# A change to a kernel

A Trainium2 kernel in raw Bass. Each change is traced through the code before it is run; then its result is given, and at the end why.

## The inputs

The reference program's inputs, by name, type and shape:

~~~text
L0_attn_base: bfloat16 [8, 512, 256]
L0_attn_Wq: bfloat16 [256, 256]
L0_attn_bq: bfloat16 [256]
L0_attn_Wk: bfloat16 [256, 256]
L0_attn_bk: bfloat16 [256]
L0_attn_Wv: bfloat16 [256, 256]
L0_attn_bv: bfloat16 [256]
L0_attn_Wo: bfloat16 [256, 256]
L0_attn_bo: bfloat16 [256]
L0_ffn_gate_w: float32 [8, 256]
L0_ffn_gate_b: float32 [8]
L0_ffn_w1: bfloat16 [8, 176, 256]
L0_ffn_w2: bfloat16 [8, 256, 176]
L0_ffn_w3: bfloat16 [8, 176, 256]
L0_ffn_sw1: bfloat16 [176, 256]
L0_ffn_sw2: bfloat16 [256, 176]
L0_ffn_sw3: bfloat16 [176, 256]
L1_attn_W_in: float32 [1280, 256]
L1_attn_W_dt: float32 [512, 128]
L1_attn_b_dt: float32 [512]
L1_attn_conv_w: float32 [512, 1, 4]
L1_attn_conv_b: float32 [512]
L1_attn_A_log: float32 [512, 16]
L1_attn_D_param: float32 [512]
L1_attn_W_out: float32 [256, 512]
L1_ffn_W_fc: float32 [1024, 256]
L1_ffn_W_proj: float32 [256, 1024]
~~~

## The kernel

This version passes the check below. Parts that the changes do not touch are left out, as marked.

~~~python
from contextlib import ExitStack
import concourse.bass as bass
from concourse import mybir
F32 = mybir.dt.float32
BF16 = mybir.dt.bfloat16
ALU = mybir.AluOpType
ACT = mybir.ActivationFunctionType
AX = mybir.AxisListType
P = 128
NBATCH = 8
T = 512
NT = T // P
D = 256
KD = D // P
HEADS = 2
ATTN_SCALE = 0.08837890625
NEXP = 8
# ... lines 18 to 23 left out
DIN = 512
CT = DIN // P
NST = 16
NXB = 4
PE_PART = 2
POOL_STATES = (0, 2)
TAPS = 4
FF = 1024
FM = FF // P
GROUP = 64
PER = 64
FPER = 2 * PER
BPER = 3 * PER
# ... lines 37 to 40 left out
ZC, XC, BC, CC, DC = 0, 512, 1024, 1088, 1600
WCOLS = 1728
class Seq:
    def __init__(self, n, reg=None, unit=PER):
        self.n, self.reg, self.par, self.unit = n, reg, n % 2, unit
    def count(self, per, c):
        if self.reg is None:
            return self.n * per + c
        return (self.reg if per == self.unit else self.reg * (per // self.unit)) + (self.n * per + c)
def is_seq(s, n):
    return s.reg is None and s.n == n
def wait(eng, sem, value):
    if not (isinstance(value, int) and value <= 0):
        eng.wait_ge(sem, value)
def counted(eng, value):
# ... lines 56 to 64 stand in the diff
         [("G", (site, "root"))], [("V", (site, "center"))], [("V", (site, "inverse"))], [("V", (site, "divide"))]]
    if add:
        r.append([(add, (site, "add"))])
# ... lines 68 to 75 left out
    for at, rounds in lists:
        for k, rnd in enumerate(rounds):
            out[at + k] = out[at + k] + rnd
    return out
def front_rounds():
# ... lines 81 to 96 left out
    gate += [[("G", ("gate_root", t))] for t in range(NT)]
    gate += [[("V", "gate_bias")], [("V", "gate_gt")], [("V", "gate_eq")], [("V", "gate_low")], [("V", "gate_or")],
             [("V", "gate_rank")], [("V", "gate_pick")], [("V", "cw_hi")], [("V", "cw_rest")], [("V", "cw_mid")],
             [("V", "cw_lo")], [("P", "cw_turn")], [("A", "cw_turned")]]
# ... lines 101 to 107 stand in the diff
    c_work = pipelined([("P", "c"), ("A", "c_out"), ("S", "c_store")], CT)
    x_work = pipelined([("P", "x"), ("A", "x_out"), ("V", "conv"), ("A", "x_tanh"), ("V", "u", 3)], CT)
    r += side_by_side((0, b_work), (1, c_work), (3, x_work))
    r += pipelined([("P", "d", 0), ("A", "d_abs", 1), ("A", "d_exp", 2), ("V", "d_round", 3), ("V", "d_fix", 4),
                    ("A", "d_log", 5), ("V", "d_sum", 6), ("G", "delta", 7), ("G", "du", 8)], CT)
# ... lines 113 to 128 stand in the diff
        r += [[(e, (n, w))] for e, n in (("S", "load"), ("V", "cast"), ("V", "abs"), ("V", "sum"), ("V", "mean"),
                                         ("V", "clip"), ("V", "above"), ("V", "below"), ("V", "plus"), ("V", "minus"),
                                         ("V", "sign"), ("V", "scale"), ("P", "turn"), ("A", "turned"))]
    return r
FRONT, BACK, QUANT, GATE = front_rounds(), back_rounds(), quant_rounds(), gate_rounds()
COST = {
    "x_turn": 8, "x_turned": 13, "qk": 12, "v": 12, "qk_out": 13, "v_out": 12, "scores": 7, "raw": 13, "exp": 14,
    "turn": 8, "turned": 13, "pv": 12, "pv_out": 8, "wo": 12, "wo_out": 12, "y_turn": 8, "y_turned": 13, "gate": 15,
# ... lines 137 to 144 stand in the diff
OWN = 3
def cost(rnd):
# ... lines 147 to 150 left out
def place_of(rounds, step):
    return next(k for k, rnd in enumerate(rounds) if any(st == step for _, st in rnd))
def places(rounds):
    at = {}
# ... lines 155 to 160 left out
def sandwich(nc, base, wqT, bq, wkT, b_k, wvT, bv, woT, bo, gateT, gate_b, w1T, w3T, w2T, winT, wdtT, b_dt,
# ... lines 162 to 164 left out
    with ctx:
        def sb(name, shape, dt=F32):
            return ctx.enter_context(nc.sbuf_tensor(name, shape, dt))
        def sem(name):
            return ctx.enter_context(nc.semaphore(name))
        wq, wk, wv, wo = (sb(n, [P, KD, D], BF16) for n in ("wq", "wk", "wv", "wo"))
        bqk = sb("bqk", [P, 2, HEADS], BF16)
        bqk_f = sb("bqk_f", [P, 2, HEADS])
        bvo = sb("bvo", [P, 2, D], BF16)
        wg_f = sb("wg_f", [P, KD, NEXP])
        wg_r = sb("wg_r", [P, KD, NEXP])
        wg = sb("wg", [P, KD, 3, NEXP], BF16)
# ... lines 177 to 179 left out
        win = sb("win", [P, KD, 3, WCOLS], BF16)
        wdt = sb("wdt", [P, DIN])
        wout = sb("wout", [P, CT, D])
        fcT = sb("fcT", [P, KD, FF])
        pjT = sb("pjT", [P, FM, D])
        idf = sb("idf", [P, P])
        idb = sb("idb", [P, P], BF16)
# ... lines 187 to 189 left out
        b2 = sb("b2", [P, CT])
        cw4 = sb("cw4", [P, CT, TAPS])
        cb = sb("cb", [P, CT])
        a_neg = sb("a_neg", [P, CT, NST])
        a_in = sb("a_in", [P, CT, NST])
        dpar = sb("dpar", [P, CT])
# ... lines 196 to 199 left out
        xn = sb("xn", [P, NT, D], BF16)
        xT = sb("xT", [P, KD, T], BF16)
        x1 = sb("x1", [P, NT, D], BF16)
        x2 = sb("x2", [P, 2, NT, D], BF16)
        hT = sb("hT", [P, 2, KD, T], BF16)
        b_rows = sb("b_rows", [P, 2, 2, T], BF16)
        u, delta, du = (sb(n, [P, CT + 1, T]) for n in ("u", "delta", "du"))
        NCB, NDA, NDB, NS, NP, NQS = 2, 4, 2, 3, 3, 2
# ... lines 208 to 214 left out
        yd = sb("yd", [P, CT, T])
        arena = sb("arena", [P, 8704])
        def view(at, shape, dt=F32):
            n = 1
            for s in shape:
                n *= s
            words = n if dt == F32 else n // 2
            v = arena[:, at:at + words]
            if dt != F32:
                v = v.bitcast(dt)
            if len(shape) == 1:
                return v
            names = "abcd"[:len(shape)]
            return v.rearrange(f"p ({' '.join(names)}) -> p {' '.join(names)}", **dict(zip(names[1:], shape[1:])))
# ... lines 229 to 249 left out
        tn = view(0, [NT, D])
        x3 = view(1024, [NT, D])
# ... lines 252 to 255 left out
        zs = view(1280, [CT, T])
        st_f = view(0, [2048])
        st_b = view(2048, [2048], BF16)
# ... lines 259 to 270 stand in the diff
        esb = sb("esb", [P, 4, 2], BF16)
        hf4 = sb("hf4", [P, NT])
# ... lines 273 to 279 left out
        rms_e, rms_r, r2, o_v, o_s = (sb(f"rm{i}", [P, NT]) for i in range(5))
# ... lines 281 to 284 left out
        ps_x = ctx.enter_context(nc.psum_tensor("ps_x", [P, 5, T], F32))
        def xb(i):
            return ps_x[:, i, :].bitcast(BF16)
        front = {e: sem(f"front_{n}_done") for e, n in zip("PAVG", ("pe", "act", "dve", "pool"))}
        back = {e: sem(f"back_{n}_done") for e, n in zip("PAVG", ("pe", "act", "dve", "pool"))}
        x_loaded = sem("x_loaded")
        c_stored = [sem(f"c_stored{i}") for i in range(2)]
        out_stored = sem("out_stored")
        b_spread = sem("b_spread")
        driven = sem("driven")
        decayed = sem("decayed")
        scanned = sem("scanned")
        multiplied = sem("multiplied")
        pool_multiplied = sem("pool_multiplied")
        summed = sem("summed")
        reduced = sem("reduced")
        y_taken = sem("y_taken")
        c_spread = [sem(f"c_spread{i}") for i in range(4)]
        weighted = sem("weighted")
        tapped = sem("tapped")
        w_first = sem("w_first")
        w_moe = sem("w_moe")
        w_ssm = sem("w_ssm")
        w_in = sem("w_in")
        w_ffn = sem("w_ffn")
# ... lines 310 to 315 stand in the diff
        def fr(s, e, step):
            return s.count(FPER, FRONT_AT[e][step])
        def bk(s, e, step):
            return s.count(BPER, BACK_AT[e][step])
        def slot(s, ct):
            return ct if ct < CT - 1 else CT - 1 + s.par
        def last_inc(at, e, step, ins, sems, per):
            n = len(at[e])
            ins.then_inc(sems[e], per - n + 1 if at[e][step] == n else 1)
        def f_done(e, step, ins):
# ... lines 326 to 333 stand in the diff
            for t in range(NT):
                ins = nc.vector.bn_aggr(mv[site][:, t, :], st6[site][:, t, :])
            return ins
        def norm_eps(site):
# ... lines 338 to 348 stand in the diff
                for t in range(NT):
                    ins = nc.tensor.transpose(xb(dst_bank)[:, k * T + t * P:k * T + (t + 1) * P],
                                              src[:, t, k * P:(k + 1) * P], idb[:])
# ... lines 352 to 360 left out
        def front_pe(eng, s, step):
            name = step[0] if isinstance(step, tuple) else step
            i = step[1] if isinstance(step, tuple) else 0
            if name == "x_turn":
                if s.n >= 2 or s.reg is not None:
                    eng.wait_ge(back["A"], s.count(BPER, BACK_AT["A"][("relu", FM - 1)] - 2 * BPER))
# ... lines 367 to 373 left out
            elif name == "qk":
                eng.wait_ge(front["A"], fr(s, "A", "x_turned"))
# ... lines 376 to 381 left out
            elif name == "v":
                eng.wait_ge(front["A"], fr(s, "A", ("qk_out", 1)))
                for t in range(NT):
                    o = ps_x[:, t // 2, (t % 2) * D:(t % 2 + 1) * D]
                    for k in range(KD):
                        ins = nc.tensor.matmul(o, xT[:, k, t * P:(t + 1) * P], wv[:, k, :],
                                               start=(k == 0), stop=(k == KD - 1))
            elif name == "scores":
# ... lines 390 to 395 stand in the diff
                    ins = nc.tensor.matmul(ps_x[:, 2 * (i % 2) + j, :], qT[:, i // 2, t * P:(t + 1) * P],
                                           kT[:, i // 2, :], start=True, stop=True)
# ... lines 398 to 452 left out
            elif name == "down":
                eng.wait_ge(front["V"], fr(s, "V", ("gated", MCH - 1)))
                t = i
                o = ps_x[:, t // 2, (t % 2) * D:(t % 2 + 1) * D]
                for m in range(MCH):
                    k = LASTM if m == MCH - 1 else P
# ... lines 459 to 465 stand in the diff
                    eng.wait_ge(ready_in, 1)
                eng.wait_ge(front["A"], fr(s, "A", "h_turned"))
                ins = project(ps_x[:, 3, :], DC, P, hT[:, s.par])
# ... lines 469 to 496 left out
            elif name == "d":
                if i == 0:
                    eng.wait_ge(front["A"], fr(s, "A", ("c_out", 3)))
                if i == 0 and is_seq(s, 0):
                    eng.wait_ge(w_ssm, 16 * SSM_N)
                if i >= 2:
                    eng.wait_ge(front["A"], fr(s, "A", ("d_abs", i - 2)))
                ins = nc.tensor.matmul(ps_x[:, i % 2, :], wdt[:, i * P:(i + 1) * P], dtl, start=True, stop=True)
            f_done("P", step, ins)
        def back_pe(eng, s, step):
            name = step[0] if isinstance(step, tuple) else step
            i = step[1] if isinstance(step, tuple) else 0
            if name == "z":
                if s.reg is not None or s.n < NBATCH - 1:
                    nxt = Seq(s.n + 1, s.reg, s.unit)
                    if i == 0:
                        eng.wait_ge(front["A"], fr(nxt, "A", ("c_out", CT - 1)))
                    elif i < 3:
                        eng.wait_ge(front["V"], fr(nxt, "V", ("conv", i + 1)))
                elif i == 0:
                    eng.wait_ge(back["V"], s.count(BPER, 0))
                if i == 3:
                    eng.wait_ge(back["V"], bk(s, "V", ("z_silu", 0)))
                ins = project(ps_x[:, 2 + i % 3, :], ZC + i * P, P, hT[:, s.par])
            elif name == "wout":
                eng.wait_ge(back["V"], bk(s, "V", ("gated_y", CT - 1)))
# ... lines 523 to 535 stand in the diff
            elif name == "fc":
                if i == 0:
                    eng.wait_ge(back["A"], bk(s, "A", "f_turned"))
                if i >= 2:
                    eng.wait_ge(back["A"], bk(s, "A", ("relu", i - 2)))
# ... lines 541 to 543 left out
            elif name == "ms":
                eng.wait_ge(back["G"], bk(s, "G", ("fourth", i)))
# ... lines 546 to 548 left out
            elif name == "proj":
                eng.wait_ge(back["A"], bk(s, "A", ("square", FM - 1)))
# ... lines 551 to 556 left out
        def scan_pe(eng, s, j, part):
            n = 0 if (j, part) == (-1, 0) else j + 2 if part == 1 else -1
            if 0 <= n < PER:
# ... lines 560 to 562 left out
                ct, st = n // NST, n % NST
# ... lines 564 to 567 left out
            if part == PE_PART and 0 <= n < PER and n % 4 == 3:
# ... lines 569 to 571 left out
                nc.tensor.matmul(ps_y[:], idf[:], quad_sum[:, n // 4 % NQS, :], start=(n % NST == 3),
                                 stop=(n % NST == NST - 1)).then_inc(reduced, 4)
        def front_act(eng, s, step):
# ... lines 575 to 581 stand in the diff
                eng.wait_ge(front["P"], fr(s, "P", ("qk", i)))
                nc.scalar.copy(qT[:, i, :], ps_x[:, 0, :])
                ins = nc.scalar.copy(kT[:, i, :], ps_x[:, 1, :])
# ... lines 585 to 596 left out
            elif name == "exp":
                eng.wait_ge(front["V"], fr(s, "V", ("shift", i)))
# ... lines 599 to 647 left out
            elif name == "x_out":
# ... lines 649 to 654 left out
                ins = act(xc[:, i % 2, :], ps_x[:, 3 + i % 2, :], ACT.Identity, bias=cb[:, i:i + 1],
                          scale=cw4[:, i, TAPS - 1:TAPS])
# ... lines 657 to 666 left out
            elif name == "d_exp":
                eng.wait_ge(front["A"], fr(s, "A", ("d_abs", i)))
# ... lines 669 to 673 left out
        def free_slot(eng, s, ct):
            back_by = 1 if ct < CT - 1 else 2
            wait(eng, y_taken, s.count(PER, NST * (ct + 1) - back_by * PER))
        def back_act(eng, s, step):
# ... lines 678 to 684 stand in the diff
                    eng.wait_ge(front["V"], fr(nxt, "V", ("u", CT - 1)))
                elif i == 0:
                    eng.wait_ge(back["G"], s.count(BPER, 0))
                    eng.wait_ge(out_stored, s.count(PER, 0))
                ins = act(zs[:, i, :], ps_x[:, 2 + i % 3, :], ACT.Tanh, scale=0.5)
            elif name == "f_turned":
                eng.wait_ge(back["P"], bk(s, "P", "f_turn"))
                ins = nc.scalar.copy(x3T, ps_x[:, 2:4, :])
            elif name == "relu":
                eng.wait_ge(back["P"], bk(s, "P", ("fc", i)))
                if i >= 1:
                    eng.wait_ge(back["A"], bk(s, "A", ("square", i - 1)))
                ins = act(rl, ps_x[:, i % 2, :], ACT.Relu)
            elif name == "square":
                eng.wait_ge(back["A"], bk(s, "A", ("relu", i)))
                ins = act(hf[:, i, :], rl, ACT.Square)
            b_done("A", step, ins)
        def scan_act(eng, s, j, part):
            n = j + 1
            if part == 0 and 0 <= n < PER:
                ct, st = n // NST, n % NST
# ... lines 706 to 710 left out
                nc.scalar.activation(decay[:, n % NDA, :], delta[:, slot(s, ct), :], ACT.Exp,
                                     scale=a_neg[:, ct, st:st + 1]).then_inc(decayed, 1)
        def front_dve(eng, s, step):
# ... lines 714 to 716 left out
            psum_tile = lambda t: ps_x[:, t // 2, (t % 2) * D:(t % 2 + 1) * D]
            sources = {"x": (lambda t: x_in[:, t, :], lambda t: xn[:, t, :]),
# ... lines 719 to 722 left out
            if i == "stats":
                if name == "x":
                    eng.wait_ge(x_loaded, s.count(PER, PER))
                elif name == "a":
# ... lines 727 to 737 stand in the diff
                ins = norm_aggr(name)
# ... lines 739 to 747 stand in the diff
                ins = nc.vector.tensor_copy(vb[name][:], mv[name][:, :, 1])
            elif i == "eps16":
# ... lines 750 to 754 left out
            elif i == "inverse":
                eng.wait_ge(front["G"], fr(s, "G", (name, "root")))
                ins = nc.vector.reciprocal(ri[name][:], sd[name][:])
            elif i == "divide":
                eng.wait_ge(front["V"], fr(s, "V", (name, "inverse")))
# ... lines 760 to 766 stand in the diff
                    wait(eng, back["G"], s.count(BPER, BACK_AT["G"][("w", "add")] - 2 * BPER))
                    ins = tt(x2[:, s.par], x1[:], xn[:], ALU.add)
# ... lines 769 to 772 left out
            elif name in ("v_bias", "wo_bias"):
                eng.wait_ge(front["A"], fr(s, "A", "v_out" if name == "v_bias" else "wo_out"))
                dst, j = (vv, 0) if name == "v_bias" else (yo, 1)
                ins = tt(dst, dst, bvo[:, j:j + 1, :].broadcast_to([P, NT, D]), ALU.add)
            elif name in ("v_relu", "wo_relu"):
                eng.wait_ge(front["V"], fr(s, "V", "v_bias" if name == "v_relu" else "wo_bias"))
                dst = (vv if name == "v_relu" else yo).rearrange("p t d -> p (t d)")
# ... lines 780 to 817 left out
            elif name in ("gate_gt", "gate_eq"):
# ... lines 819 to 821 left out
                dst, op = (g_gt, ALU.is_gt) if name == "gate_gt" else (g_eq, ALU.is_equal)
# ... lines 823 to 885 left out
            elif name == "conv":
                eng.wait_ge(front["A"], fr(s, "A", ("x_out", i)))
                for back_by in range(1, TAPS):
                    dst = xc[:, i % 2, back_by:T]
# ... lines 890 to 908 left out
            elif name == "d_sum":
                eng.wait_ge(front["V"], fr(s, "V", ("d_fix", i)))
# ... lines 911 to 917 left out
        def back_dve(eng, s, step):
            name = step[0] if isinstance(step, tuple) else step
            i = step[1] if isinstance(step, tuple) else 0
            ts, tt = nc.vector.tensor_scalar, nc.vector.tensor_tensor
            wo_tile = lambda t: ps_x[:, t // 2, (t % 2) * D:(t % 2 + 1) * D]
# ... lines 923 to 935 stand in the diff
                ins = norm_aggr(name)
            elif i == "eps":
                if name == "o":
                    eng.wait_ge(back["V"], bk(s, "V", "o_var"))
                    ins = ts(ve["o"][:], o_v[:], LN_EPS, None, ALU.add)
# ... lines 941 to 951 stand in the diff
            elif name == "gated_y":
                eng.wait_ge(back["V"], bk(s, "V", ("z_silu", i)))
                eng.wait_ge(y_taken, s.count(PER, NST * (i + 1)))
                ins = tt(yd[:, i, :], yd[:, i, :], zs[:, i, :], ALU.mult)
            elif name == "rms_eps":
                eng.wait_ge(back["P"], bk(s, "P", ("ms", FM - 1)))
                ins = ts(rms_e[:], ps_x[:, 4, 0:NT], 1.0 / FF, F32_EPS, ALU.mult, ALU.add)
            elif name == "o_r2":
                eng.wait_ge(back["G"], bk(s, "G", "rms"))
                ins = tt(r2[:], rms_r[:], rms_r[:], ALU.mult)
            elif name == "o_var":
                eng.wait_ge(back["V"], bk(s, "V", "o_r2"))
                ins = tt(o_v[:], mv["o"][:, :, 1], r2[:], ALU.mult)
            elif name == "o_scale":
                eng.wait_ge(back["G"], bk(s, "G", ("o", "rstd")))
                ins = tt(o_s[:], rs["o"][:], rms_r[:], ALU.mult)
            b_done("V", step, ins)
        def scan_dve(eng, s, j, part):
            if part == 0 and 0 <= j < PER:
                ct = j // NST
# ... lines 972 to 988 left out
            if part == 2 and 0 <= n < PER and n % 4 not in POOL_STATES:
# ... lines 990 to 993 left out
                last = n - NP
# ... lines 995 to 1000 left out
            if part == 1 and 0 <= n < PER and n % NST == NST - 1:
                ct = n // NST
# ... lines 1003 to 1027 left out
        def front_pool(eng, s, step):
# ... lines 1029 to 1040 left out
            elif name == "delta":
                eng.wait_ge(front["V"], fr(s, "V", ("d_sum", i)))
                ins = tt(delta[:, slot(s, i), :], du[:, slot(s, i), :], delta[:, slot(s, i), :], ALU.add)
            elif name == "du":
                eng.wait_ge(front["G"], fr(s, "G", ("delta", i)))
# ... lines 1046 to 1048 left out
        def back_pool(eng, s, step):
            name = step[0] if isinstance(step, tuple) else step
            i = step[1] if isinstance(step, tuple) else 0
            tt = nc.gpsimd.tensor_tensor
            if i == "rstd":
# ... lines 1054 to 1060 stand in the diff
                else:
                    eng.wait_ge(out_stored, s.count(PER, 0))
                ins = tt(x3, x2[:, s.par], tn, ALU.add)
            elif name == "fourth":
                eng.wait_ge(back["A"], bk(s, "A", ("square", i)))
                if i >= 2:
                    eng.wait_ge(back["P"], bk(s, "P", ("ms", i - 2)))
                ins = tt(h4[:, i % 2, :], hf[:, i, :], hf[:, i, :], ALU.mult)
            elif name == "rms":
# ... lines 1070 to 1076 stand in the diff
            i = s.n if s.reg is None else s.reg + s.n
            return ap[bass.ds(i, 1)].rearrange("o (t p) d -> p (o t) d", p=P)
# ... lines 1079 to 1081 left out
        def front_sync(eng, s, step):
# ... lines 1083 to 1086 left out
            eng.dma_start(c_rows[s.par, i], cs[:, i, :]).then_inc(c_stored[i % 2], 32)
        def back_sync(eng, s, step):
            eng.wait_ge(back["G"], bk(s, "G", ("o", "add")))
            eng.dma_start(seq_rows(out, s), x3).then_inc(out_stored, PER)
# ... lines 1091 to 1105 left out
        def quant_step(e, eng, step):
# ... lines 1107 to 1110 left out
            if name == "load":
                if w == 0:
# ... lines 1113 to 1115 left out
                    src = w_fc.rearrange("(a p) d -> p a d", p=P)
                    dst = st_f.rearrange("p (a d) -> p a d", d=D)
                else:
                    eng.wait_ge(quant["V"], QUANT_AT["V"][("cast", 0)])
                    src = w_proj.rearrange("(a p) d -> p a d", p=P)
                    dst = st_f.rearrange("p (a d) -> p a d", d=FF)
# ... lines 1122 to 1158 left out
            elif name == "turn":
                eng.wait_ge(quant["V"], QUANT_AT["V"][("scale", w)])
# ... lines 1161 to 1165 left out
                for bank in range(2):
                    for a in range(8):
                        at = a * D + bank * P if w == 0 else bank * FF + a * P
                        ins = nc.tensor.transpose(xb(bank)[:, a * P:(a + 1) * P], st_q[:, at:at + P], idb[:])
            elif name == "turned":
# ... lines 1171 to 1174 left out
                else:
                    for c in range(2):
# ... lines 1177 to 1187 stand in the diff
                    if who == e:
                        fn(eng, s, step)
        def iteration(e, eng, fns, s, first=False, last=False):
# ... lines 1191 to 1209 left out
            for k, at in enumerate(slots):
                if scan_fn is not None:
                    scan_fn(eng, s, STEPS[k // 3], k % 3)
                for kind, who, step in (x for rnd in at for x in rnd):
# ... lines 1214 to 1216 left out
                        quant_step(e, eng, step)
                    elif kind == "front":
# ... lines 1219 to 1226 stand in the diff
                iteration(e, eng, fns, Seq(2, reg))
            iteration(e, eng, fns, Seq(NBATCH - 1), last=True)
            back_alone(e, eng, fns[2], Seq(NBATCH - 1))
        block = ctx.enter_context(nc.Block())
        @block.sync
        def _(sp):
            sp.dma_start(x_in[:], seq_rows(base, Seq(0))).then_inc(x_loaded, PER)
            kp = lambda a: a.rearrange("(k p) n -> p k n", p=P)
            col = lambda a: a.rearrange("(t p) -> p t", p=P)
            with nc.allow_non_contiguous_dma("small columns"):
# ... lines 1237 to 1247 left out
                for dst, src in ((w1[:], kp(w1T)), (w3[:], kp(w3T)),
                                 (w2[:, 0:MCH - 1, :], w2T[0:(MCH - 1) * P, :].rearrange("(m p) d -> p m d", p=P)),
                                 (w2[0:LASTM, MCH - 1, :], w2T[(MCH - 1) * P:, :])):
                    sp.dma_start(dst, src).then_inc(w_moe, 16)
                for dst, src in ((wdt[:], wdtT), (cw4[:], conv_w.rearrange("(t p) k -> p t k", p=P)), (cb[:], col(conv_b)),
                                 (dpar[:], col(d_param)), (wout[:], woutT.rearrange("(t p) d -> p t d", p=P))):
                    sp.dma_start(dst, src).then_inc(w_ssm, 16)
# ... lines 1255 to 1263 left out
            sp.wait_ge(out_stored, PER * NBATCH)
        @block.tensor
        def _(pe):
            program("P", pe, (scan_pe, front_pe, back_pe))
# ... lines 1268 to 1276 stand in the diff
        @block.vector
        def _(dve):
            linked = [0]
            def link(ins):
                linked[0] += 1
                ins.then_inc(prep_link, 1)
                dve.wait_ge(prep_link, linked[0])
            tt, copy = nc.vector.tensor_tensor, nc.vector.tensor_copy
            nc.vector.memset(half[:], 0.5)
# ... lines 1286 to 1333 stand in the diff
    from concourse.bass_utils import run_bass_kernel_spmd as run
    i = {k: np.asarray(v) for k, v in inputs.items()}
# ... lines 1336 to 1360 left out
    args = [nc.dram_tensor(k, a.shape, mybir.dt.from_np(a.dtype), kind="ExternalInput").ap() for k, a in arrays.items()]
    args.append(nc.dram_tensor("out_0", (NBATCH, T, D), F32, kind="ExternalOutput").ap())
# ... lines 1363 to 1365 left out
~~~

## The check

Each version is built for the chip and then run in the instruction-level simulator with its race detector on. The run must end, and the outputs must be finite and agree with the reference within bounds. A version can fail by a data race, a semaphore race, a deadlock, NaN or inf, wrong values, a read of memory that it has not written, or a refusal by the build. The simulator fills memory that was never written with NaN and refuses most reads of bytes that still belong to an earlier tile.

## Change 1, to the kernel above

~~~diff
--- before.py
+++ after.py
@@ -56,9 +56,13 @@
     return value if isinstance(value, int) else eng.to_reg(value)
 def rounds_norm(site, add=None):
     r = [[("V", (site, "stats"))], [("V", (site, "aggr"))], [("V", (site, "eps"))],
-         [("G", (site, "rstd"))], [("V", (site, "apply"))]]
+         [("G", (site, "rstd"))], [("V", (site, "shift"))], [("A", (site, "apply"))]]
     if add:
         r.append([(add, (site, "add"))])
+    return r
+def by_tile(product, site):
+    r = [[("P", (product, t))] for t in range(NT)]
+    r[2].append(("V", (site, "stats0")))
     return r
 def rounds_norm_bf16(site, add=None):
     r = [[("V", (site, "stats"))], [("V", (site, "aggr"))], [("V", (site, "round"))], [("V", (site, "eps16"))],
@@ -101,7 +105,7 @@
     moe = pipelined([("P", "up", 0), ("A", "tanh", 1), ("P", "weigh", 1), ("V", "gated", 2)], MCH)
     moe = [[(e, st) for e, st in rnd if not (st[0] == "weigh" and st[1] < MCH - RCH)] for rnd in moe]
     r += side_by_side((0, gate), (1, moe[0:1]), (7, moe[1:2]), (10, moe[2:3])) + moe[3:]
-    r += [[("P", ("down", t))] for t in range(NT)] + rounds_norm("m", "V") + rounds_norm("h")
+    r += by_tile("down", "m") + rounds_norm("m", "V") + rounds_norm("h")
     r += [[("P", "h_turn")], [("A", "h_turned")]]
     b_work = [[("P", "dt"), ("P", "bm")], [("A", "dt_out"), ("V", "b_hi")], [("V", "b_rest")], [("V", "b_mid")],
               [("V", "b_lo")], [("P", "b_turn")], [("A", "b_turned")]]
@@ -113,16 +117,18 @@
     return r
 def back_rounds():
     r = [[("V", ("gated_y", CT - 1))]]
-    r += [[("P", ("wout", t))] for t in range(NT)] + rounds_norm("w", "G") + rounds_norm("f")
+    r += by_tile("wout", "w") + rounds_norm("w", "G") + rounds_norm("f")
     r += [[("P", "f_turn")], [("A", "f_turned")]]
     r += pipelined([("P", "fc"), ("A", "relu"), ("A", "square"), ("G", "fourth"), ("P", "ms")], FM)
-    r += [[("P", ("proj", t))] for t in range(NT)] + [[("V", "rms_eps")], [("G", "rms")], [("V", ("o", "stats"))], [("V", ("o", "aggr"))],
+    r += by_tile("proj", "o")
+    r += [[("V", "rms_eps")], [("G", "rms")], [("V", ("o", "stats"))], [("V", ("o", "aggr"))],
           [("V", "o_r2")], [("V", "o_var")], [("V", ("o", "eps"))], [("G", ("o", "rstd"))], [("V", "o_scale")],
-          [("V", ("o", "apply"))], [("G", ("o", "add"))], [("S", "store")]]
+          [("V", ("o", "shift"))], [("A", ("o", "apply"))], [("G", ("o", "add"))], [("S", "store")]]
     return r
 def gate_rounds():
     r = pipelined([("P", "z"), ("A", "z_tanh"), ("V", "z_silu"), ("V", "gated_y")], CT)
-    return [[(e, st) for e, st in rnd if st != ("gated_y", CT - 1)] for rnd in r[:-1]]
+    r = [[(e, st) for e, st in rnd if st != ("gated_y", CT - 1)] for rnd in r[:-1]]
+    return r + [[("P", ("wout_most", bank))] for bank in range(2)]
 def quant_rounds():
     r = []
     for w in range(2):
@@ -137,8 +143,8 @@
     "gate_abs": 6, "gate_exp": 5, "gate_log": 5, "gate_root": 15, "cw_turn": 6, "cw_turned": 5, "up": 12, "tanh": 8, "weigh": 7,
     "down": 14, "h_turn": 8, "h_turned": 13, "dt": 15, "dt_out": 7, "bm": 28, "b_turn": 9, "b_turned": 12, "c": 15,
     "c_out": 8, "c_store": 20, "x": 16, "x_out": 8, "x_tanh": 8, "d": 12, "d_abs": 12, "d_exp": 8, "d_log": 8,
-    "d_fix": 15, "d_sum": 15, "delta": 15, "du": 15, "rstd": 10, "root": 10,
-    "z": 15, "z_tanh": 8, "wout": 17, "add": 26, "f_turn": 20, "f_turned": 13, "fc": 21, "relu": 8,
+    "d_fix": 15, "d_sum": 15, "delta": 15, "du": 15, "rstd": 10, "apply": 16, "root": 10,
+    "z": 15, "z_tanh": 8, "wout": 8, "wout_most": 30, "add": 26, "f_turn": 20, "f_turned": 13, "fc": 21, "relu": 8,
     "square": 8, "fourth": 15, "ms": 12, "proj": 35, "rms": 10, "store": 5, "load": 60,
 }
 HOP = 4
@@ -259,12 +265,13 @@
         st_a = view(3072, [2048], BF16)
         st_q = view(4096, [2048], BF16)
         win_f = c_all[:, :, :, :].rearrange("p a b t -> p (a b t)")[:, 0:2560].rearrange("p (k n) -> p k n", k=KD)
-        win_r = view(6144, [KD, 1280])
+        win_r = u[:].rearrange("p a t -> p (a t)").rearrange("p (k n) -> p k n", k=KD)
         sites = ["x", "a", "y", "m", "h", "w", "f", "o"]
         st6 = {s: sb(f"st_{s}", [P, NT, 6]) for s in sites}
         mv = {s: sb(f"mv_{s}", [P, NT, 2]) for s in sites}
         ve = {s: sb(f"ve_{s}", [P, NT]) for s in sites}
         rs = {s: sb(f"rs_{s}", [P, NT]) for s in sites}
+        sh = {s: sb(f"sh_{s}", [P, NT]) for s in "mhwfo"}
         carrier = sb("carrier", [P, 1])
         mb, vb, sd, ri = ({s: sb(f"{n}_{s}", [P, NT], dt) for s in "xay"}
                           for n, dt in (("mb", BF16), ("vb", BF16), ("sd", BF16), ("ri", F32)))
@@ -310,6 +317,7 @@
         prep_link = sem("prep_link")
         ready_first = sem("ready_first")
         ready_a = sem("ready_a")
+        ready_out = sem("ready_out")
         ready_in = sem("ready_in")
         quant = {e: sem(f"quant_{n}_done") for e, n in zip("PAVS", ("pe", "act", "dve", "dma"))}
         FIRST_N, MOE_N, SSM_N = 14, 4, 5
@@ -326,8 +334,8 @@
             last_inc(FRONT_AT, e, step, ins, front, FPER)
         def b_done(e, step, ins):
             last_inc(BACK_AT, e, step, ins, back, BPER)
-        def norm_stats(eng, site, src):
-            for t in range(NT):
+        def norm_stats(site, src, tiles=range(NT)):
+            for t in tiles:
                 ins = nc.vector.bn_stats(st6[site][:, t, :], src(t))
             return ins
         def norm_aggr(site):
@@ -338,11 +346,12 @@
             return nc.vector.tensor_scalar(ve[site][:], mv[site][:, :, 1], LN_EPS, None, ALU.add)
         def norm_rstd(site):
             return nc.gpsimd.tensor_tensor(rs[site][:], ve[site][:], mhalf[:], ALU.pow)
-        def norm_apply(site, dst, src, scale=None):
-            scale = rs[site] if scale is None else scale
+        def norm_shift(site, scale):
+            return nc.vector.scalar_tensor_tensor(sh[site][:], mv[site][:, :, 0], -1.0, scale[:], ALU.mult, ALU.mult)
+        def norm_apply(site, dst, src, scale):
             for t in range(NT):
-                ins = nc.vector.tensor_scalar(dst(t), src(t), mv[site][:, t, 0:1], scale[:, t:t + 1],
-                                              ALU.subtract, ALU.mult)
+                ins = nc.scalar.activation(dst(t), src(t), ACT.Identity, bias=sh[site][:, t:t + 1],
+                                           scale=scale[:, t:t + 1])
             return ins
         def turn_bf16(dst_bank, src):
             for k in range(KD):
@@ -390,6 +399,7 @@
                 eng.wait_ge(front["V"], fr(s, "V", ("qk_bias", 1)))
                 eng.wait_ge(front["A"], fr(s, "A", ("raw", i - 2) if i >= 2 else "v_out"))
                 if i == 1 and (s.n >= 2 or s.reg is not None):
+                    eng.wait_ge(back["A"], s.count(BPER, -BPER))
                     eng.wait_ge(back["V"], s.count(BPER, -BPER))
                 for j in range(2):
                     t = 2 * (i % 2) + j
@@ -459,7 +469,7 @@
                     ins = nc.tensor.matmul(o, hm[0:k, m, t * P:(t + 1) * P], w2[0:k, m, :],
                                            start=(m == 0), stop=(m == MCH - 1))
             elif name == "h_turn":
-                eng.wait_ge(front["V"], fr(s, "V", ("h", "apply")))
+                eng.wait_ge(front["A"], fr(s, "A", ("h", "apply")))
                 ins = turn_bf16(2, xn)
             elif name == "dt":
                 if is_seq(s, 0):
@@ -523,13 +533,25 @@
                 if i == 0 and (s.reg is not None or s.n < NBATCH - 1):
                     for e in "AVG":
                         eng.wait_ge(front[e], s.count(FPER, 2 * FPER))
-                t = i
-                o = ps_x[:, t // 2, (t % 2) * D:(t % 2 + 1) * D]
-                for ct in range(CT):
-                    ins = nc.tensor.matmul(o, yd[:, ct, t * P:(t + 1) * P], wout[:, ct, :],
-                                           start=(ct == 0), stop=(ct == CT - 1))
+                t, ct = i, CT - 1
+                ins = nc.tensor.matmul(ps_x[:, t // 2, (t % 2) * D:(t % 2 + 1) * D], yd[:, ct, t * P:(t + 1) * P],
+                                       wout[:, ct, :], start=False, stop=True, skip_group_check=True)
+            elif name == "wout_most":
+                if s.reg is not None or s.n < NBATCH - 1:
+                    nxt = Seq(s.n + 1, s.reg, s.unit)
+                    eng.wait_ge(front["A"], fr(nxt, "A", ("d_abs", CT - 1)))
+                else:
+                    eng.wait_ge(back["A"], s.count(BPER, 0))
+                if is_seq(s, 0):
+                    eng.wait_ge(ready_out, 1)
+                eng.wait_ge(back["V"], bk(s, "V", ("gated_y", CT - 2)))
+                for t in (2 * i, 2 * i + 1):
+                    for ct in range(CT - 1):
+                        ins = nc.tensor.matmul(ps_x[:, i, (t % 2) * D:(t % 2 + 1) * D], yd[:, ct, t * P:(t + 1) * P],
+                                               wout[:, ct, :], start=(ct == 0 and t == 2 * i), stop=False,
+                                               skip_group_check=True)
             elif name == "f_turn":
-                eng.wait_ge(back["V"], bk(s, "V", ("f", "apply")))
+                eng.wait_ge(back["A"], bk(s, "A", ("f", "apply")))
                 for k in range(KD):
                     for t in range(NT):
                         ins = nc.tensor.transpose(ps_x[:, 2 + k, t * P:(t + 1) * P], tn[:, t, k * P:(k + 1) * P], idf[:])
@@ -575,7 +597,12 @@
             name = step[0] if isinstance(step, tuple) else step
             i = step[1] if isinstance(step, tuple) else 0
             act = nc.scalar.activation
-            if name == "x_turned":
+            if i == "apply":
+                eng.wait_ge(front["V"], fr(s, "V", (name, "shift")))
+                psum_tile = lambda t: ps_x[:, t // 2, (t % 2) * D:(t % 2 + 1) * D]
+                ins = norm_apply(name, lambda t: xn[:, t, :],
+                                 psum_tile if name == "m" else lambda t: x2[:, s.par, t, :], rs[name])
+            elif name == "x_turned":
                 eng.wait_ge(front["P"], fr(s, "P", "x_turn"))
                 ins = nc.scalar.copy(xT[:], xb(0))
             elif name == "qk_out":
@@ -678,7 +705,12 @@
             name = step[0] if isinstance(step, tuple) else step
             i = step[1] if isinstance(step, tuple) else 0
             act = nc.scalar.activation
-            if name == "z_tanh":
+            if i == "apply":
+                eng.wait_ge(back["V"], bk(s, "V", (name, "shift")))
+                src = {"w": lambda t: ps_x[:, t // 2, (t % 2) * D:(t % 2 + 1) * D], "f": lambda t: x3[:, t, :],
+                       "o": lambda t: ps_x[:, 2 + t // 2, (t % 2) * D:(t % 2 + 1) * D]}
+                ins = norm_apply(name, lambda t: tn[:, t, :], src[name], o_s if name == "o" else rs[name])
+            elif name == "z_tanh":
                 eng.wait_ge(back["P"], bk(s, "P", ("z", i)))
                 if i == 0 and (s.reg is not None or s.n < NBATCH - 1):
                     nxt = Seq(s.n + 1, s.reg, s.unit)
@@ -727,11 +759,14 @@
                     eng.wait_ge(front["V"], fr(s, "V", "wo_relu"))
                 elif name == "y":
                     eng.wait_ge(front["V"], fr(s, "V", ("a", "add")))
-                elif name == "m":
-                    eng.wait_ge(front["P"], fr(s, "P", ("down", NT - 1)))
                 elif name == "h":
                     eng.wait_ge(front["V"], fr(s, "V", ("m", "add")))
-                ins = norm_stats(eng, name, sources[name][0])
+                if name == "m":
+                    eng.wait_ge(front["P"], fr(s, "P", ("down", NT - 1)))
+                ins = norm_stats(name, sources[name][0], range(2 if name == "m" else 0, NT))
+            elif i == "stats0":
+                eng.wait_ge(front["P"], fr(s, "P", ("down", 1)))
+                ins = norm_stats(name, sources[name][0], range(2))
             elif i == "aggr":
                 eng.wait_ge(front["V"], fr(s, "V", (name, "stats")))
                 nc.vector.memset(carrier[:], 0.0)
@@ -739,9 +774,9 @@
             elif i == "eps":
                 eng.wait_ge(front["V"], fr(s, "V", (name, "aggr")))
                 ins = norm_eps(name)
-            elif i == "apply":
+            elif i == "shift":
                 eng.wait_ge(front["G"], fr(s, "G", (name, "rstd")))
-                ins = norm_apply(name, sources[name][1], sources[name][0])
+                ins = norm_shift(name, rs[name])
             elif i == "round":
                 eng.wait_ge(front["V"], fr(s, "V", (name, "aggr")))
                 nc.vector.tensor_copy(mb[name][:], mv[name][:, :, 0])
@@ -760,7 +795,10 @@
                 for t in range(NT):
                     ins = ts(sources[name][1](t), sources[name][1](t), ri[name][:, t:t + 1], None, ALU.mult)
             elif i == "add":
-                eng.wait_ge(front["V"], fr(s, "V", (name, "divide" if name == "a" else "apply")))
+                if name == "a":
+                    eng.wait_ge(front["V"], fr(s, "V", ("a", "divide")))
+                else:
+                    eng.wait_ge(front["A"], fr(s, "A", ("m", "apply")))
                 if name == "a":
                     ins = tt(x1[:], x_in[:], xn[:], ALU.add)
                 else:
@@ -923,13 +961,15 @@
             pj_tile = lambda t: ps_x[:, 2 + t // 2, (t % 2) * D:(t % 2 + 1) * D]
             src = {"w": wo_tile, "f": lambda t: x3[:, t, :], "o": pj_tile}
             if i == "stats":
-                if name == "w":
-                    eng.wait_ge(back["P"], bk(s, "P", ("wout", NT - 1)))
-                elif name == "f":
+                if name == "f":
                     eng.wait_ge(back["G"], bk(s, "G", ("w", "add")))
-                elif name == "o":
-                    eng.wait_ge(back["P"], bk(s, "P", ("proj", NT - 1)))
-                ins = norm_stats(eng, name, src[name])
+                    ins = norm_stats(name, src[name])
+                else:
+                    eng.wait_ge(back["P"], bk(s, "P", ("wout" if name == "w" else "proj", NT - 1)))
+                    ins = norm_stats(name, src[name], range(2, NT))
+            elif i == "stats0":
+                eng.wait_ge(back["P"], bk(s, "P", ("wout" if name == "w" else "proj", 1)))
+                ins = norm_stats(name, src[name], range(2))
             elif i == "aggr":
                 eng.wait_ge(back["V"], bk(s, "V", (name, "stats")))
                 nc.vector.memset(carrier[:], 0.0)
@@ -941,11 +981,11 @@
                 else:
                     eng.wait_ge(back["V"], bk(s, "V", (name, "aggr")))
                     ins = norm_eps(name)
-            elif i == "apply":
-                eng.wait_ge(back["G"], bk(s, "G", (name, "rstd")))
+            elif i == "shift":
                 if name == "o":
                     eng.wait_ge(back["V"], bk(s, "V", "o_scale"))
-                ins = norm_apply(name, lambda t: tn[:, t, :], src[name], o_s if name == "o" else None)
+                eng.wait_ge(back["G"], bk(s, "G", (name, "rstd")))
+                ins = norm_shift(name, o_s if name == "o" else rs[name])
             elif name == "z_silu":
                 eng.wait_ge(back["A"], bk(s, "A", ("z_tanh", i)))
                 ins = nc.vector.scalar_tensor_tensor(zs[:, i, :], zs[:, i, :], 1.0, ps_x[:, 2 + i % 3, :], ALU.add, ALU.mult)
@@ -1054,7 +1094,7 @@
                 eng.wait_ge(back["V"], bk(s, "V", (name, "eps")))
                 ins = norm_rstd(name)
             elif name == "w":
-                eng.wait_ge(back["V"], bk(s, "V", ("w", "apply")))
+                eng.wait_ge(back["A"], bk(s, "A", ("w", "apply")))
                 if s.reg is not None or s.n < NBATCH - 1:
                     for k in range(2):
                         eng.wait_ge(c_stored[k], s.count(PER, 2 * PER))
@@ -1070,7 +1110,7 @@
                 eng.wait_ge(back["V"], bk(s, "V", "rms_eps"))
                 ins = tt(rms_r[:], rms_e[:], mhalf[:], ALU.pow)
             elif name == "o":
-                eng.wait_ge(back["V"], bk(s, "V", ("o", "apply")))
+                eng.wait_ge(back["A"], bk(s, "A", ("o", "apply")))
                 ins = tt(x3, x3, tn, ALU.add)
             b_done("G", step, ins)
         def seq_rows(ap, s):
@@ -1177,11 +1217,13 @@
                         ins = nc.scalar.copy(pjT[:, :, c * P:(c + 1) * P], xb(c).rearrange("p (m d) -> p m d", m=FM))
             ins.then_inc(quant[e], 1)
         STEPS = range(-1, PER + 4)
-        def front_alone(e, eng, fn, s):
-            for rnd in FRONT:
+        def front_alone(e, eng, fn, s, extra=None):
+            for k, rnd in enumerate(FRONT):
                 for who, step in rnd:
                     if who == e:
                         fn(eng, s, step)
+                if extra is not None:
+                    extra(k)
         def back_alone(e, eng, fn, s):
             for rnd in BACK:
                 for who, step in rnd:
@@ -1219,8 +1261,8 @@
                         front_fn(eng, after, step)
                     else:
                         back_fn(eng, s if kind == "gate" else before, step)
-        def program(e, eng, fns):
-            front_alone(e, eng, fns[1], Seq(0))
+        def program(e, eng, fns, extra=None):
+            front_alone(e, eng, fns[1], Seq(0), extra)
             iteration(e, eng, fns, Seq(0), first=True)
             with eng.Fori(0, PER * (NBATCH - 2), 2 * PER) as reg:
                 iteration(e, eng, fns, Seq(1, reg))
@@ -1268,9 +1310,11 @@
         @block.scalar
         def _(act):
             nc.scalar.preload_act_table_set("exp_and_others")
-            act.wait_ge(w_in, 48)
-            nc.scalar.activation(a_in[:], a_in[:], ACT.Exp).then_inc(ready_a, 1)
-            program("A", act, (scan_act, front_act, back_act))
+            def extra(k):
+                if k == place_of(FRONT, "x_turned"):
+                    act.wait_ge(w_in, 48)
+                    nc.scalar.activation(a_in[:], a_in[:], ACT.Exp).then_inc(ready_a, 1)
+            program("A", act, (scan_act, front_act, back_act), extra)
         @block.gpsimd
         def _(pool):
             program("G", pool, (scan_pool, front_pool, back_pool))
@@ -1286,48 +1330,60 @@
             nc.vector.memset(mhalf[:], -0.5)
             nc.vector.memset(hf4[:], 0.5)
             nc.vector.memset(ones_f[:], 1.0)
-            dve.wait_ge(w_first, 16 * FIRST_N)
-            copy(idb[:], idf[:])
-            copy(bqk_f[:], bqk[:])
-            link(copy(wg[:, :, 0, :], wg_f[:]))
-            link(tt(wg_r[:], wg_f[:], wg[:, :, 0, :], ALU.subtract))
-            link(copy(wg[:, :, 1, :], wg_r[:]))
-            tt(wg[:, :, 2, :], wg_r[:], wg[:, :, 1, :], ALU.subtract).then_inc(ready_first, 1)
-            dve.wait_ge(w_ssm, 16 * SSM_N)
-            nc.vector.tensor_scalar(dpar[:], dpar[:], 0.5, None, ALU.mult)
-            nc.vector.tensor_scalar(wout[:].rearrange("p c d -> p (c d)"), wout[:].rearrange("p c d -> p (c d)"), 0.5, None,
-                                    ALU.mult)
-            dve.wait_ge(w_in, 48)
-            dve.wait_ge(ready_a, 1)
-            nc.vector.tensor_scalar(a_neg[:], a_in[:], -1.0, None, ALU.mult)
-            link(nc.vector.tensor_scalar(b2[:], b2[:], 2.0, None, ALU.mult))
             parts = lambda k, part: ((win[:, k, part, 0:DIN], slice(0, DIN)), (win[:, k, part, BC:WCOLS], slice(576, 1280)),
                                      (win[:, k, part, XC:XC + DIN].rearrange("p (a r n) -> p a r n", a=NXB, n=NST)[:, :, 0],
                                       slice(512, 576)))
             def staged(buf, k, cols):
                 v = buf[:, k, cols]
                 return v.rearrange("p (a n) -> p a n", n=NST) if cols == slice(512, 576) else v
-            for part in range(3):
-                for k in range(KD):
-                    if part < 2:
-                        for dst, cols in parts(k, part):
-                            last = copy(dst, staged(win_f if part == 0 else win_r, k, cols))
-                    else:
-                        for (dst, cols), (mid, _) in zip(parts(k, 2), parts(k, 1)):
-                            last = tt(dst, staged(win_r, k, cols), mid, ALU.subtract)
-                link(last)
-                if part == 0:
+            def prepare(at):
+                begin = place_of(FRONT, ("x", "divide"))
+                if at == place_of(FRONT, ("x", "stats")):
+                    dve.wait_ge(w_first, 16 * FIRST_N)
+                    copy(idb[:], idf[:])
+                    copy(bqk_f[:], bqk[:])
+                    link(copy(wg[:, :, 0, :], wg_f[:]))
+                    link(tt(wg_r[:], wg_f[:], wg[:, :, 0, :], ALU.subtract))
+                    link(copy(wg[:, :, 1, :], wg_r[:]))
+                    tt(wg[:, :, 2, :], wg_r[:], wg[:, :, 1, :], ALU.subtract).then_inc(ready_first, 1)
+                elif at == begin:
+                    dve.wait_ge(w_in, 48)
                     for k in range(KD):
-                        for hi, cols in parts(k, 0):
-                            last = tt(staged(win_r, k, cols), staged(win_f, k, cols), hi, ALU.subtract)
+                        for dst, cols in parts(k, 0):
+                            last = copy(dst, staged(win_f, k, cols))
                     link(last)
-            for part in range(3):
-                for k in range(KD):
-                    v = win[:, k, part, XC:XC + DIN].rearrange("p (a r n) -> p a r n", a=NXB, n=NST)
-                    for r in range(1, DIN // (NXB * NST)):
-                        last = copy(v[:, :, r], v[:, :, 0])
-            last.then_inc(ready_in, 1)
-            program("V", dve, (scan_dve, front_dve, back_dve))
+                elif at in (begin + 1, begin + 2):
+                    k = at - begin - 1
+                    for hi, cols in parts(k, 0):
+                        last = tt(staged(win_r, k, cols), staged(win_f, k, cols), hi, ALU.subtract)
+                    link(last)
+                elif at == begin + 3:
+                    for k in range(KD):
+                        for dst, cols in parts(k, 1):
+                            last = copy(dst, staged(win_r, k, cols))
+                    link(last)
+                elif at in (begin + 4, begin + 5):
+                    k = at - begin - 4
+                    for (dst, cols), (mid, _) in zip(parts(k, 2), parts(k, 1)):
+                        last = tt(dst, staged(win_r, k, cols), mid, ALU.subtract)
+                    link(last)
+                elif begin + 6 <= at < begin + 9:
+                    part = at - begin - 6
+                    for k in range(KD):
+                        v = win[:, k, part, XC:XC + DIN].rearrange("p (a r n) -> p a r n", a=NXB, n=NST)
+                        for r in range(1, DIN // (NXB * NST)):
+                            last = copy(v[:, :, r], v[:, :, 0])
+                    link(last)
+                elif at == begin + 9:
+                    dve.wait_ge(ready_a, 1)
+                    nc.vector.tensor_scalar(a_neg[:], a_in[:], -1.0, None, ALU.mult)
+                    nc.vector.tensor_scalar(b2[:], b2[:], 2.0, None, ALU.mult).then_inc(ready_in, 1)
+                elif at == begin + 12:
+                    dve.wait_ge(w_ssm, 16 * SSM_N)
+                    nc.vector.tensor_scalar(dpar[:], dpar[:], 0.5, None, ALU.mult)
+                    flat = wout[:].rearrange("p c d -> p (c d)")
+                    nc.vector.tensor_scalar(flat, flat, 0.5, None, ALU.mult).then_inc(ready_out, 1)
+            program("V", dve, (scan_dve, front_dve, back_dve), prepare)
 def kernel(**inputs):
     import numpy as np
     import concourse.bacc as bacc
~~~

### Trace

1. Hunks in order.
 - `rounds_norm`: V apply becomes V `shift` plus A `apply`. `by_tile` adds `stats0` to the third product round.
 - Front and back rounds use it for sites m, w and o. `gate_rounds` gains two `wout_most` rounds. Costs change.
 - `win_r` moves from the arena to `u`. New are `sh` (five [P, 4] tiles) and semaphore `ready_out`.
 - `norm_stats` now takes a range of tiles. `norm_apply` becomes a ScalarE Identity activation.
 - `scores` 1 gains a wait on back A. `h_turn` and `f_turn` wait on A.
 - `wout` keeps only ct=3; `wout_most` does ct 0 to 2 into banks 0 and 1.
 - ACT and DVE gain apply, shift and stats0 branches; V's m add and the G adds wait on A.
 - `front_alone` and `program` take `extra`. The ACT and DVE preparation is interleaved with front 0.

2. `sh` and the arithmetic. `sh = mean * -1.0 * scale`, then `func(scale*x + bias)` gives `(x-mean)*scale`. For o, the scale is `o_s = rs*rms_r`, and `shift` waits for `o_scale` and `rstd`. V writes `sh` before A reads it, through the wait on `(name,"shift")`. ScalarE may read PSUM and takes [P,1] scale and bias; the outputs `xn` and `tn` are in SBUF. Identity is already used in `x_out`, and the Trainium skill's ScalarE page names it among the filler functions of every set. The operands are legal.

3. `stats0`. Tiles 0 and 1 of m and w are in bank 0, and tiles 2 and 3 in bank 1; for o they are banks 2 and 3. At round 2, V waits for product 1, then reads tiles 0 and 1 while PE writes tile 2 in the other bank. `stats` covers tiles 2 and 3 after product 3, and `aggr` waits on `stats`, which follows `stats0` on V. No bank is shared at the same time.

4. Does `wout_most` accumulate correctly? For i=0 it runs t=0 ct=0 with start=True, clearing bank 0's bits. t=0 ct=1,2 add; t=1 ct=0 has start=False and finds clear bits in columns 256 to 511, so it overwrites; ct=1,2 add. i=1 does the same in bank 1. Later `wout` t=0..3 adds ct=3 with start=False. The Trainium skill's PSUM page gives exactly this idiom, one `first_mm` for a shared bank with disjoint columns. Sums are complete.

5. Who else holds banks 0 and 1 between those halves? With a next sequence, the last front writers are `d` 0..3 in banks 0,1,0,1. `wout_most` waits for `d_abs` 3 of the next sequence. `d` 2 already overwrites bank 0 after only `d_abs` 0, so later softplus steps do not read PSUM. The z steps use banks 2,3,4,2. In the last iteration it waits for all of A's previous back, relu included. The front of s+2 starts `x_turn` only after relu of s, beyond `wout`. The partial sums survive.

6. Inputs of `wout_most`: `gated_y` 2 is awaited, which is in order after 0 and 1 on V. The scaled `wout` is covered by `ready_out` for sequence 0, and PE order carries it on. Against a cycle: `gated_y` 2 stands one round earlier than `wout_most` 0, and the z_tanh wait on u 3 places the gate near the d rounds. Taking U as u 3's round, `d` 3 is about U+4 and `wout_most` 0 at least U+5. The exact merge lines are left out; the printed relations show no cycle.

7. `win_r` in `u`: 5*512 = 2560 = 2*1280 words. Writes are at begin+1 and +2, and the last read is at begin+5, linked. V itself writes `u` much later in the front. Each preparation stage ends with a link: hi at begin, residues, mid, lo, then replicas. After link waits, each later stage reads finished bytes. `b2` signals `ready_in`, following `a_neg` on V.

8. Preparation waits. At begin+9, V waits for `ready_a`. A gives it after `x_turned`, which needs PE `x_turn`, which needs V `divide` at begin: already issued. No cycle. `w_ssm` is now awaited after `ready_in`. Could ACT `x_out` read `cw4` and `cb` early? It needs `hT`, hence A h apply, hence V h shift, which V issues after the w_ssm wait at begin+12. That closes it.

9. WAR on SBUF. A's `w` apply writes `tn`; its last reader, G `o` add, is earlier on G than w rstd, which V shift awaited. f apply follows f stats, hence G w add; o apply follows the f_turn reads through proj. m add reads `xn` before h stats and h apply. `x3` is updated by G only after A's o apply. No overlap is found.

10. PSUM readers moved to A. w apply reads banks 0 and 1; `fc` waits on `f_turned`. m apply precedes `h_turned`, which `dt` awaits. o apply reads banks 2 and 3; `scores` 1 writes both and now waits for A. The remaining writer is `z`. With a next sequence it waits on front A of the next, later on A than back of s-1. In the last iteration, `z` 0 waits only `back["V"], s.count(BPER, 0)` = 7*192 = 1344. V's last increment is now before A's o apply. Can z 0 write bank 2 during that read?

11. The direct wait does not order it. An indirect chain exists: A issues decays in program order after o apply, V scans and G sums use them, and `scan_pe` reductions wait on those sums. The gate needs y_taken 48 by `gated_y` 2, so its eight rounds belong near steps 50 and later, while back has roughly fifty rounds out of 69*3 = 207 slots. PE has then consumed decays issued well after o apply. The slot placement is left out, so this is likely rather than shown.

12. `scores` 1 waiting for A needs o apply ahead of A's `raw` 1. That placement also lies in left-out lines; the front's x_turn already trails relu and several rounds of qk and v stand between, while o apply comes about 17 rounds after relu. Some risk of a cycle remains, though V's completion was demanded at that same point before.

13. Weighing: no fault is certain from the printed lines. The riskiest access is `z` 0 on bank 2 in the last iteration, closed by the decay-to-reduction chain if the gate sits late. Next is the A wait in `scores` 1. The forecast is a pass, with a data race as the leading alternative.

Verdict before the run: it passes the check (chance of passing: 66 in 100).

### Result

The version failed with a data race.

~~~text
PsumBankConflict: PSUM bank conflict (core 0): PE WRITE(ps_x) and the earlier Activation READ(ps_x) both use PSUM bank 5, partitions 0-31, and nothing orders them: the earlier instruction is Activation instruction #1400 and engine PE is only synchronized with Activation instructions through #1398.
Prior Instruction I-5960 : ACT Activation out=[dt.float32@arena_set+256:[[8704, 128], [1, 256]]] in=[dt.float32@ps_x_set+1280:[[2560, 128], [1, 256]], dt.float32@sh_o_set+1:[[4, 128], [1, 1]], dt.float32@rm4_set+1:[[4, 128], [1, 1]], 0] func=ActivationFunctionType.Identity 
Current Instruction I-3740 :  PE Matmult wait:S[back_dve_done]>=1344 out=[dt.float32@ps_x_set+1024:[[2560, 128], [1, 512]]] in=[dt.bfloat16@hT_set+1024:[[2048, 128], [1, 512]], dt.bfloat16@win_set:[[10368, 128], [1, 128]]] start_tensor_calc=True stop_tensor_calc=False tile_size=(128, 128) tile_position=(0, 0) 
~~~

## Trying a fix

Steps 10 and 11 name this access. Activation #1400 is `o` apply tile 1, reading `ps_x+1280`; I-3740 is `z` 0 writing `ps_x+1024`. Its wait for 1344 covers V alone, and PE knows Activation only through #1398. The final `z` 0 needs A's 1344 too.

~~~diff
--- before.py
+++ after.py
@@ -526,4 +526,5 @@
                 elif i == 0:
                     eng.wait_ge(back["V"], s.count(BPER, 0))
+                    eng.wait_ge(back["A"], s.count(BPER, 0))
                 if i == 3:
                     eng.wait_ge(back["V"], bk(s, "V", ("z_silu", 0)))
~~~

A's last back increment belongs to `o` apply, so 1344 puts all four tile reads before `z` 0; `z` 1 follows in PE order. `z_tanh` 0 already needs G's `add`, hence this apply, so A reaches it without needing `z`. A cycle through a decay between them is unlikely, though the slots are left out. Other banks already have waits on A; a hidden second fault is the main risk. Chance of passing: 86 in 100.

The patched version passed the check.

The run confirms that the added wait on `back["A"]` closes the reported conflict and brings no cycle in the simulator; the patched version was not run on a chip. It cures the fault. It gives up only the overlap of `z` 0, and of the PE work queued behind it, with the end of the previous `o` apply, in the last iteration. The forecast's word on a cycle rested partly on left-out slots. The printed lines show no second place to mend.

## Why change 1 failed

Before the change V itself made the read, so V's count covered it. The Trainium skill's PSUM page says that a TensorE write and a ScalarE read in one bank and quadrant at once raise `PSUM_COLLISION`, and colliding reads mostly get wrong data. A chip is exposed to harm whenever the two overlap, and also if the write lands first (not run).

The trace in hindsight. Step 10 asked the right question: "Can z 0 write bank 2 during that read?". Step 11 admitted that "The direct wait does not order it", then relied on decays, sums and reductions that PE would have consumed, and step 13 counted this as closing the access. The message refutes it: nothing that PE had waited for carried ScalarE's progress as far as the read.

The chain also placed the whole gate late by a wait that `z` does not have. `eng.wait_ge(y_taken, s.count(PER, NST * (i + 1)))` stands in `gated_y`, and `z` 0 opens the gate rounds. The same diff held a plain sign: the last-sequence branch of `wout_most` waits on `back["A"]` at `s.count(BPER, 0)`, and `scores` 1 gained a wait on `back["A"]`, while `z` 0 kept only V.

The possible cycle of step 12 is not a fault that the check finds: the patched version still has the wait in `scores` 1. The counts of 8 gate rounds, 69*3 = 207 slots and 1344 hold.

To carry over. When a read moves from one engine to another, find every wait that stood for that read through the old engine's counter, boundary branches included, and require an order after the new engine's read: a wait on its counter, or a chain of waits that the code shows. An assumed chain through other work is not enough.
